# A change to a kernel

A Trainium2 kernel in raw Bass. Each change is traced through the code before it is run; then its result is given, and at the end why.

## The inputs

From the reference program:

~~~python
kernel_name = 'mk_conv_preact_d1_conv_nchw64_12e633'
~~~

The reference program's inputs, by name, type and shape:

~~~text
x: float32 [16, 64, 192, 192]
L0_conv_w1: float32 [8, 16]
L0_conv_b1: float32 [8]
L0_conv_w2: float32 [144, 8]
L0_conv_b2: float32 [144]
L0_conv_lk_filter: float32 [16, 16, 13, 13]
L0_conv_fusion_w: float32 [64, 64]
L0_conv_fusion_b: float32 [64]
~~~

## The kernel

This version passes the check below. Parts that the changes do not touch are left out, as marked.

~~~python
from contextlib import ExitStack
import concourse.bass as bass
from concourse import mybir
F32 = mybir.dt.float32
F16 = mybir.dt.float16
ALU = mybir.AluOpType
ACT = mybir.ActivationFunctionType
AX = mybir.AxisListType
B, C, H, W = 16, 64, 192, 192
ATT = 16
IDT = C - ATT
HID = 8
LK, SK = 13, 3
PH, PW = 4, 2
NQ = H // PH
BY, BM = 4, 4
T = 12
TS = T // 2
P4 = NQ // T
P8 = 2 * P4
NW = W // 4
MW = NW + 1
PIX = P4 * 2 * W
HALF = 2 * W
R = 16
ZROWS = NQ + 1
ZS = 64.0
WS = 1024.0
WF = 48.0
TINY = 1e-30
MID = [(by, m) for by in (1, 2) for m in (0, 1)]
BLOCKS = MID + [(by, m) for by in range(BY) for m in range(-1, BM - 1) if (by, m) not in MID]
NM, NB = len(MID), len(BLOCKS)
NS = NB - NM
NPOS = PH * PW
NT = SK * SK
GN_EPS = 1e-5
EDGE = 6
CHAIN = 32
SCALES_AT = 11
_C = {}
# ... lines 42 to 46 left out
NCONST = _at
def build(nc, x, wbase, consts, tap, out):
    with ExitStack() as ctx:
        def sb(name, shape, dt=F32):
            return ctx.enter_context(nc.sbuf_tensor(name, shape, dt))
        def ps(name, shape):
            return ctx.enter_context(nc.psum_tensor(name, shape, F32))
        def sem(name):
            return ctx.enter_context(nc.semaphore(name))
# ... lines 56 to 124 left out
        same_ready = sem("same_ready")
        conv_done = [sem(f"conv_done{k}") for k in range(3)]
# ... lines 127 to 135 left out
        b_copied = sem("b_copied")
        ab_ready = sem("ab_ready")
        even_ready = sem("even_ready")
        odd_ready = sem("odd_ready")
# ... lines 140 to 142 left out
        z_ready = sem("z_ready")
# ... lines 144 to 153 left out
        mid_ready = sem("mid_ready")
# ... lines 155 to 158 left out
        def c(name):
            a, n = _C[name]
            return cst[:, a:a + n]
        def mid(e):
            n = NM * NPOS
            return m_sum[:, :] if e == 2 else w_mid[:, e * n:(e + 1) * n, :].rearrange("p n m -> p (n m)")
        def same(e):
            return (s_sum if e == 2 else s_base[:, e:e + 1, :]).rearrange("p s n -> p (s n)")
# ... lines 167 to 171 left out
        att_v = x.rearrange("b c (p k l) w -> b k l c p w", k=2, l=2)
        def images(eng, image):
            image(eng, 0, 0, True, False)
            with eng.Fori(0, (B - 2) // 2) as i:
                image(eng, 2 * i + 1, 1, False, False)
                image(eng, 2 * i + 2, 0, False, False)
            image(eng, B - 1, (B - 1) % 2, False, True)
        def wait_apart(eng, waited, count):
            eng.wait_ge(waited, count)
            eng.sem_inc(apart, 1)
        def parts_of_x():
# ... lines 183 to 186 left out
        def _(sp):
            def load_x(b, t, slot, landed, before=None):
                if before is not None:
                    wait_apart(sp, landed, before)
                for k, part, ch in parts_of_x():
                    sp.dma_start(xr[part, bass.ds(slot, 1), :].rearrange("c s (p n) -> c (s p) n", p=P4),
                                 x_v[bass.ds(b, 1), k, ch, bass.ds(P4 * t, P4), :].rearrange("b c p n -> (b c) p n")
                                 ).then_inc(landed, 16)
            def store(b, t, slot, m):
                wait_apart(sp, out_ready, m + 1)
                for k, part, ch in parts_of_x():
                    sp.dma_start(out_v[bass.ds(b, 1), k, ch, bass.ds(P4 * t, P4), :].rearrange("b c p n -> (b c) p n"),
                                 xr[part, bass.ds(slot, 1), :].rearrange("c s (p n) -> c (s p) n", p=P4)
                                 ).then_inc(x_store, 16)
                wait_apart(sp, x_store, 64 * (m + 1))
            base_v = wbase.rearrange("p (e k) -> p e k", e=2)
            sp.dma_start(m_base[:, :, :, :].rearrange("p e k m -> p e (k m)"), base_v[:, :, 0:NM * 128]).then_inc(base_load, 16)
            sp.dma_start(s_base, base_v[:, :, NM * 128:]).then_inc(base_load, 16)
            for m in range(T):
                load_x(0, m, m, x_first[m % 4], 64 * (m // 4) if m >= 4 else None)
            for k in range(R - T):
                if k == 1:
                    sp.wait_ge(same_ready, 3)
                load_x(1, k, T + k, x_load[k % 2], 64 * (k // 2) if k >= 2 else None)
            with sp.Fori(0, B - 2) as b:
                with sp.Fori(0, 4) as g:
                    for u in range(2):
                        m = b * T + g * 2 + u
                        store(b, g * 2 + u, m % R, m)
                        load_x(b + 1, g * 2 + u + 4, m % R, x_load[u], 64 * (6 * b + g + 2))
                with sp.Fori(0, 2) as g:
                    for u in range(2):
                        m = b * T + 8 + g * 2 + u
                        store(b, 8 + g * 2 + u, m % R, m)
                        load_x(b + 2, g * 2 + u, m % R, x_load[u], 64 * (6 * b + g + 6))
            b = B - 2
            for t in range(8):
                store(b, t, (b * T + t) % R, b * T + t)
                load_x(b + 1, t + 4, (b * T + t) % R, x_load[t % 2], 64 * (6 * b + t // 2 + 2))
            for t in range(8, T):
                store(b, t, (b * T + t) % R, b * T + t)
            with sp.Fori(0, T) as t:
                m = (B - 1) * T + t
                store(B - 1, t, m % R, m)
            sp.wait_ge(x_store, 64 * B * T)
# ... lines 232 to 238 left out
        def z_wide_parts(t):
            return [(q0, n, r0, [(0, 128)] if parts[0] == (0, 64) else parts) for q0, n, r0, parts in z_parts(t)]
        SETUP = 14
        @block.gpsimd
        def _(pool):
            def load_att(b, t, par, s):
                if s is not None:
                    pool.wait_ge(z_norm, s - 1)
                for ix in range(PW):
                    for h in range(2):
                        if isinstance(t, int) and t == 0:
                            p0, n, r0 = 0, 5 + h, 1 - h
                        elif isinstance(t, int) and t == T - 1:
                            p0, n, r0 = 45 + h, 3 - h, 0
                        else:
                            p0, n, r0 = P4 * t + 1 + h, P4, 0
                        at = 64 * ix + 32 * h
                        for l in range(2):
                            pool.dma_start(raw[at + 16 * l:at + 16 * l + 16, par, r0:r0 + n, :],
                                           att_v[bass.ds(b, 1), 1 - h, l, 0:ATT, bass.ds(p0, n), :]
                                           .rearrange("b c p w -> (b c) p w")).then_inc(att_load[par], 16)
            load_att(0, 0, 0, None)
            load_att(0, 1, 1, None)
            pool.wait_ge(setup_chain, SETUP)
            nc.gpsimd.partition_all_reduce(magmax[:, :], mags[:, :], 128, bass.bass_isa.ReduceOp.max).then_inc(setup_max, 1)
            def largest(b):
                wait_apart(pool, prep_dve, CHAIN * b + 19)
                nc.gpsimd.partition_all_reduce(wmax[:, :], kmax[:, :], 128,
                                               bass.bass_isa.ReduceOp.max).then_inc(max_ready, 1)
            def middle_blocks(b):
                wait_apart(pool, prep_dve, CHAIN * b + 21)
                nc.gpsimd.tensor_tensor(w_mid[:, :, :],
                                        vtap[:, :].rearrange("p (n o) -> p n o", o=1).to_broadcast([128, 2 * NM * NPOS, ATT]),
                                        c("delta").rearrange("p (o m) -> p o m", o=1).to_broadcast([128, 2 * NM * NPOS, ATT]),
                                        ALU.mult).then_inc(mid_made, 1)
                pool.wait_ge(mid_made, 3 * b + 1)
                nc.gpsimd.tensor_tensor(w_mid[:, :, :], w_mid[:, :, :],
                                        m_base[:, :, :, :].rearrange("p e k (n m) -> p (e k n) m", m=ATT),
                                        ALU.add).then_inc(mid_made, 1)
                pool.wait_ge(mid_made, 3 * b + 2)
                nc.gpsimd.tensor_tensor(m_sum[:, :], mid(0), mid(1), ALU.add).then_inc(mid_made, 1)
            def image(eng, b, par, first, last):
                with eng.Fori(1, T // 2 - 1) as j:
                    for u in range(2):
                        load_att(b, 2 * j + u, u, b * T + 2 * j + u)
                for t in (T - 2, T - 1):
                    load_att(b, t, t % 2, b * T + t)
                if not last:
                    for t in (0, 1):
                        load_att(b + 1, t, t, (b + 1) * T + t)
                    largest(b + 1)
                    middle_blocks(b + 1)
            largest(0)
            middle_blocks(0)
            images(pool, image)
        @block.scalar
        def _(act):
            act.dma_start(cst[:, :], consts).then_inc(const_load, 16)
            act.dma_start(taps[:, :, :], tap.rearrange("p (n t) -> p n t", t=NT)).then_inc(const_load, 16)
            def evacuate(g, par):
                act.wait_ge(fuse_done, g + 1)
                nc.scalar.activation(fus[:, :, 0:HALF], fus[:, :, 0:HALF], ACT.Identity,
                                     bias=c("fb"), scale=unscale[:, par:par + 1]).then_inc(fused_ready, 1)
            def identity_part(g, par):
                for h in range(P4):
                    if not (isinstance(g, int) and g == 0):
                        act.wait_ge(f_split, P4 * g + h - 3)
                    src = xr[0:96, bass.ds(g % R, 1), h * HALF:(h + 1) * HALF].rearrange("p s n -> p (s n)")
                    nc.scalar.activation(f_z[:, h, :], src, ACT.Identity,
                                         bias=shf[0:96, par, 0:1], scale=scl[0:96, par, 0:1]).then_inc(f_norm, 1)
            def conv_part(g, h, s, e):
                act.wait_ge((even_ready, odd_ready)[e], s + 1)
                if h == 0 and e == 0 and not (isinstance(g, int) and g == 0):
                    act.wait_ge(fuse_done, g - 1)
                y = (y_even, y_odd)[e]
                for j in range(4):
                    last = nc.scalar.activation(place(f_hi[:, h, :], j, e), y[32 * j:32 * j + 32, P4 * h:P4 * h + P4, :], ACT.Copy)
                last.then_inc(f_conv, 1)
            def move_a(s, par):
                act.wait_ge(conv_done[0], s + 1)
                if not (isinstance(s, int) and s == 0):
                    act.wait_ge(f_ready, 2 * s)
                a = conv[:, 0, 0:P8 * MW].rearrange("p (a n) -> p a n", a=P8)
                nc.scalar.activation(y_odd[0:64, :, :], a[64:128, :, 0:NW], ACT.Copy, scale=cscale[64:128, par:par + 1])
                nc.scalar.activation(y_odd[64:128, :, :], a[0:64, :, 1:MW], ACT.Copy,
                                     scale=cscale[0:64, par:par + 1]).then_inc(a_moved, 1)
            def copy_b(s, par):
                act.wait_ge(conv_done[1], s + 1)
                nc.scalar.activation(y_even[:, :, :], conv[:, 1, 0:P8 * NW].rearrange("p (a n) -> p a n", a=P8), ACT.Copy,
                                     scale=cscale[:, par:par + 1]).then_inc(b_copied, 1)
            def z_piece(t, par, ipar, s):
                act.wait_ge(att_load[par], 128 * ((s - par) // 2 + 1) if isinstance(s, int) else (s - par) * 64 + 128)
                if not (isinstance(s, int) and s == 0):
                    act.wait_ge(z_ready, s)
                for q0, n, r0, parts in z_parts(t):
                    for a, b in parts:
                        j0 = 2 if a < 64 else 0
                        last = nc.scalar.activation(z_f[a:b, r0:r0 + n, j0:j0 + W], raw[a:b, par, r0:r0 + n, :], ACT.Identity,
                                                    bias=shf[a:b, ipar, 1:2], scale=scl[a:b, ipar, 1:2])
                last.then_inc(z_norm, 1)
                act.wait_ge(z_norm, s + 1)
                for q0, n, r0, parts in z_wide_parts(t):
                    for a, b in parts:
                        for e in range(2):
                            nc.scalar.activation(z_hi[a:b, e, bass.ds(q0, n), :], z_f[a:b, r0:r0 + n, e:4 * MW:4], ACT.Copy)
                act.wait_ge(z_added, s + 1)
                for q0, n, r0, parts in z_wide_parts(t):
                    for a, b in parts:
                        last = nc.scalar.activation(z_hi[a:b, 2, bass.ds(q0, n), :], z_sum[a:b, r0:r0 + n, :], ACT.Copy)
                last.then_inc(z_high, 1)
            def prep_root(b):
                act.wait_ge(prep_dve, CHAIN * b + 4)
                nc.scalar.activation(root[:, :], vg[:, :], ACT.Sqrt).then_inc(root_ready, 1)
            def prep_hidden(b):
                act.wait_ge(prep_dve, CHAIN * b + 14)
                nc.scalar.activation(hid[:, :], hpre[:, :], ACT.Gelu).then_inc(hid_ready, 1)
            def high_of(b, e, s):
                act.wait_ge(mid_made, 3 * b + (3 if e == 2 else 2))
                if s is not None:
                    act.wait_ge(conv_done[e], s)
                nc.scalar.activation(w_hi[:, e, 0:NM, :].rearrange("p k m -> p (k m)"), mid(e), ACT.Copy,
                                     scale=wscale[:, 0:1]).then_inc(mid_high, 1)
            def high_of_fusion(b, par):
                act.wait_ge(prep_dve, CHAIN * b + CHAIN)
                nc.scalar.activation(a_hi[:, par, :], c("fw"), ACT.Copy, scale=avec[:, 0:1]).then_inc(a_high, 1)
            def image(eng, b, par, first, last):
                def step(t):
                    s = b * TS + t
                    at = t if isinstance(t, int) else None
                    old = 1 - par if at == 0 else par
                    begin = first and at == 0
                    ahead = at == TS - 1 and not last
                    if not begin:
                        conv_part(2 * s - 2, 0, s - 1, 1)
                        conv_part(2 * s - 1, 1, s - 1, 0)
                        conv_part(2 * s - 1, 1, s - 1, 1)
                    if at == 0 and not first:
                        high_of(b, 2, s)
                        high_of_fusion(b, par)
                    if at != TS - 1:
                        z_piece(2 * t + 2, 0, par, 2 * s + 2)
                    if not begin:
                        evacuate(2 * s - 2, old)
                    identity_part(2 * s, par)
                    if ahead:
                        prep_root(b + 1)
                    move_a(s, par)
                    if at != TS - 1:
                        z_piece(2 * t + 3, 1, par, 2 * s + 3)
                    elif not last:
                        act.wait_ge(prep_dve, CHAIN * (b + 1) + SCALES_AT)
                        z_piece(0, 0, 1 - par, 2 * s + 2)
                        z_piece(1, 1, 1 - par, 2 * s + 3)
                        copy_b(s, par)
                        evacuate(2 * s - 1, par)
                        prep_hidden(b + 1)
                    identity_part(2 * s + 1, par)
                    if not begin and not ahead:
                        evacuate(2 * s - 1, old)
                    if not ahead:
                        copy_b(s, par)
                    else:
                        high_of(b + 1, 0, s + 1)
                        high_of(b + 1, 1, s + 1)
                    conv_part(2 * s, 0, s, 0)
                step(0)
                with eng.Fori(1, TS - 2) as t:
                    step(t)
                step(TS - 2)
                step(TS - 1)
            for e in range(3):
                act.wait_ge(setup_chain, SETUP + (7 if e == 2 else 6))
                nc.scalar.activation(w_hi[:, e, NM:NB, :].rearrange("p k m -> p (k m)"), same(e), ACT.Copy,
                                     scale=wscale[:, 0:1]).then_inc(same_high, 1)
            act.wait_ge(zeroed, 9)
            prep_root(0)
            act.wait_ge(prep_dve, SCALES_AT)
            for k in range(2):
                z_piece(k, k, 0, k)
            prep_hidden(0)
            for e in range(3):
                high_of(0, e, None)
            high_of_fusion(0, 0)
            images(act, image)
            steps, lpar = B * TS, (B - 1) % 2
            conv_part(2 * steps - 2, 0, steps - 1, 1)
            conv_part(2 * steps - 1, 1, steps - 1, 0)
            conv_part(2 * steps - 1, 1, steps - 1, 1)
# ... lines 427 to 429 left out
        def _(dve):
            def residual(g):
                dve.wait_ge(fused_ready, g + 1)
                dst = xr[:, bass.ds(g % R, 1), :].rearrange("p s (a n) -> p (s a) n", a=P4)
                nc.vector.tensor_tensor(dst, dst, fus[:, :, 0:HALF], ALU.add).then_inc(out_ready, 1)
            def identity_split(g, k):
                if not (isinstance(g, int) and g < 2):
                    dve.wait_ge(fuse_done, g - 1)
                for h in range(P4 + 1):
                    if h < P4:
                        dve.wait_ge(f_norm, P4 * g + h + 1)
                        nc.vector.tensor_copy(f_hi[0:96, k, h * HALF:(h + 1) * HALF], f_z[:, h, :]).then_inc(f_cast, 1)
                    if h > 0:
                        at = slice((h - 1) * HALF, h * HALF)
                        dve.wait_ge(f_cast, P4 * g + h)
                        nc.vector.tensor_tensor(f_lo[0:96, k, at], f_z[:, h - 1, :], f_hi[0:96, k, at],
                                                ALU.subtract).then_inc(f_split, 1)
            def conv_low(g, h, e):
                dve.wait_ge(f_conv, 2 * g + e + 1)
                y = (y_even, y_odd)[e]
                for j in range(4):
                    last = nc.vector.tensor_tensor(place(f_lo[:, h, :], j, e), y[32 * j:32 * j + 32, P4 * h:P4 * h + P4, :],
                                                   place(f_hi[:, h, :], j, e), ALU.subtract)
                if e == 1:
                    last.then_inc(f_ready, 1)
            def even_columns(s, par):
                dve.wait_ge(a_moved, s + 1)
                dve.wait_ge(b_copied, s + 1)
                nc.vector.tensor_tensor(y_odd[:, :, :], y_odd[:, :, :], y_even[:, :, :], ALU.add).then_inc(ab_ready, 1)
                dve.wait_ge(ab_ready, s + 1)
                a = conv[:, 0, 0:P8 * MW].rearrange("p (a n) -> p a n", a=P8)[:, :, 0:NW]
                nc.vector.scalar_tensor_tensor(out=y_even[:, :, :], in0=a, scalar=cscale[:, par:par + 1], in1=y_even[:, :, :],
                                               op0=ALU.mult, op1=ALU.add).then_inc(even_ready, 1)
            def odd_columns(s, par):
                dve.wait_ge(conv_done[2], s + 1)
                dve.wait_ge(even_ready, s + 1)
                nc.vector.scalar_tensor_tensor(out=y_odd[:, :, :], in0=conv[:, 2, 0:P8 * NW].rearrange("p (a n) -> p a n", a=P8),
                                               scalar=cscale[:, par:par + 1], in1=y_odd[:, :, :],
                                               op0=ALU.mult, op1=ALU.subtract).then_inc(odd_ready, 1)
            def z_split(t, s):
                dve.wait_ge(z_norm, s + 1)
                for q0, n, r0, parts in z_wide_parts(t):
                    for a, b in parts:
                        last = nc.vector.tensor_tensor(z_sum[a:b, r0:r0 + n, :], z_f[a:b, r0:r0 + n, 1:4 * MW:4],
                                                       z_f[a:b, r0:r0 + n, 2:4 * MW:4], ALU.add)
                last.then_inc(z_added, 1)
                dve.wait_ge(z_high, s + 1)
                dve.wait_ge(z_added, s + 1)
                for q0, n, r0, parts in z_wide_parts(t):
                    for a, b in parts:
                        rows = bass.ds(q0, n)
                        for e in range(2):
                            nc.vector.tensor_tensor(z_lo[a:b, e, rows, :], z_f[a:b, r0:r0 + n, e:4 * MW:4],
                                                    z_hi[a:b, e, rows, :], ALU.subtract)
                        last = nc.vector.tensor_tensor(z_lo[a:b, 2, rows, :], z_sum[a:b, r0:r0 + n, :],
                                                       z_hi[a:b, 2, rows, :], ALU.subtract)
                last.then_inc(z_ready, 1)
            def statistics(t, m, landed, count):
                dve.wait_ge(landed, count)
                for n in range(3):
                    nc.vector.bn_stats(stats[:, bass.ds(3 * t + n, 1), :].rearrange("p s n -> p (s n)"),
                                       xr[:, bass.ds(m % R, 1), 512 * n:512 * n + 512].rearrange("p s n -> p (s n)")
                                       ).then_inc(stat_done, 1)
            linked = [0]
            def link_of(b, first):
                linked[0] = first
                def link(ins):
                    ins.then_inc(prep_dve, 1)
                    linked[0] += 1
                    dve.wait_ge(prep_dve, CHAIN * b + linked[0])
                return link
            def prepare_mean(b):
                link = link_of(b, 0)
                wait_apart(dve, stat_done, 3 * T * b + 3 * T)
                link(nc.vector.bn_aggr(st[:, 0:2], stats[:, :, :].rearrange("p s n -> p (s n)")))
            def prepare_variance(b):
                link = link_of(b, 1)
                dve.wait_ge(group_mean, b + 1)
                link(nc.vector.tensor_tensor(st[:, 2:3], st[:, 0:1], small[:, 0:1], ALU.subtract))
                link(nc.vector.scalar_tensor_tensor(out=st[:, 3:4], in0=st[:, 2:3], scalar=st[:, 2:3], in1=st[:, 1:2],
                                                    op0=ALU.mult, op1=ALU.add))
                dve.wait_ge(group_stats, b + 1)
                link(nc.vector.tensor_scalar(vg[:, :], small[:, 7:12:4], GN_EPS, None, ALU.add))
            def prepare_scales(b, par):
                link = link_of(b, 4)
                dve.wait_ge(root_ready, b + 1)
                link(nc.vector.reciprocal(rstd[:, :], root[:, :]))
                link(nc.vector.tensor_tensor(newt[:, :], rstd[:, :], rstd[:, :], ALU.mult))
                link(nc.vector.tensor_tensor(newt[:, :], newt[:, :], vg[:, :], ALU.mult))
                link(nc.vector.tensor_scalar(newt[:, :], newt[:, :], -0.5, 1.5, ALU.mult, ALU.add))
                link(nc.vector.tensor_tensor(rstd[:, :], rstd[:, :], newt[:, :], ALU.mult))
                link(nc.vector.tensor_scalar(scl[:, par, :], rstd[:, :], ZS, None, ALU.mult))
                link(nc.vector.scalar_tensor_tensor(out=shf[:, par, :], in0=small[:, 4:9:4], scalar=-1.0, in1=scl[:, par, :],
                                                    op0=ALU.mult, op1=ALU.mult))
                link(nc.vector.tensor_tensor(pooled[:, :], small[:, 14:15], rstd[:, 1:2], ALU.mult))
                link(nc.vector.tensor_scalar(pw1[:, :], c("w1"), pooled[:, 0:1], None, ALU.mult))
            def prepare_kernel(b):
                link = link_of(b, 13)
                dve.wait_ge(hidden_pre, b + 1)
                link(nc.vector.tensor_tensor(hpre[:, :], small[:, 16:16 + HID], c("b1"), ALU.add))
                dve.wait_ge(hid_ready, b + 1)
                link(nc.vector.tensor_tensor(kprod[:, :, :], c("w2").rearrange("p (t j) -> p t j", j=HID),
                                             hid[:, :].rearrange("p (o j) -> p o j", o=1).to_broadcast([128, NT, HID]), ALU.mult))
                link(nc.vector.tensor_reduce(kern[:, :], kprod[:, :, :], AX.X, ALU.add))
                link(nc.vector.tensor_tensor(kern[:, :], kern[:, :], c("b2"), ALU.add))
                link(nc.vector.tensor_reduce(kmax[:, :], kern[:, :], AX.X, ALU.max, apply_absolute_value=True))
                link(nc.vector.tensor_tensor(kmax[:, :], kmax[:, :], lkmax[:, :], ALU.max))
                link(nc.vector.tensor_tensor(vprod[:, :, :], taps[:, :, :],
                                             kern[:, :].rearrange("p (o t) -> p o t", o=1).to_broadcast([128, 2 * NM * NPOS, NT]),
                                             ALU.mult))
                link(nc.vector.tensor_reduce(vtap[:, :], vprod[:, :, :], AX.X, ALU.add))
            def prepare_results(b, par):
                link = link_of(b, 21)
                dve.wait_ge(max_ready, b + 1)
                link(nc.vector.tensor_scalar(wsafe[:, :], wmax[:, :], TINY, None, ALU.max))
                link(nc.vector.tensor_scalar(avec[:, :], wsafe[:, :], c("rows")[:, 0:1], c("rows")[:, 1:2], ALU.mult, ALU.add))
                link(nc.vector.scalar_tensor_tensor(out=fscale[:, 0:1], in0=wsafe[:, :], scalar=magmax[:, 1:2], in1=magmax[:, 0:1],
                                                    op0=ALU.mult, op1=ALU.max))
                link(nc.vector.tensor_scalar(fscale[:, 0:1], fscale[:, 0:1], TINY, None, ALU.max))
                link(nc.vector.reciprocal(fscale[:, 1:2], fscale[:, 0:1]))
                link(nc.vector.tensor_scalar(fscale[:, 1:2], fscale[:, 1:2], WS, None, ALU.mult))
                link(nc.vector.tensor_tensor(avec[:, :], avec[:, :], fscale[:, 1:2], ALU.mult))
                link(nc.vector.tensor_scalar(unscale[:, par:par + 1], fscale[:, 0:1], 1.0 / WS, None, ALU.mult))
                link(nc.vector.tensor_tensor(wsafe[:, :], wsafe[:, :], wscale[:, :], ALU.mult))
                link(nc.vector.reciprocal(wsafe[:, :], wsafe[:, :]))
                link(nc.vector.tensor_scalar(cscale[:, par:par + 1], wsafe[:, :], 1.0 / ZS, None, ALU.mult))
            def low_of(b, e):
                dve.wait_ge(mid_high, 3 * b + e + 1)
                nc.vector.scalar_tensor_tensor(out=w_lo[:, e, 0:NM, :].rearrange("p k m -> p (k m)"),
                                               in0=mid(e), scalar=wscale[:, 0:1],
                                               in1=w_hi[:, e, 0:NM, :].rearrange("p k m -> p (k m)"),
                                               op0=ALU.mult, op1=ALU.subtract).then_inc(mid_ready, 1)
            def low_of_fusion(b, par):
                dve.wait_ge(a_high, b + 1)
                nc.vector.scalar_tensor_tensor(out=a_lo[:, par, :], in0=c("fw"), scalar=avec[:, 0:1], in1=a_hi[:, par, :],
                                               op0=ALU.mult, op1=ALU.subtract).then_inc(a_ready, 1)
            def image(eng, b, par, first, last):
                def stat(t):
                    odd = (t if isinstance(t, int) else stat_odd[0]) % 2
                    count = 64 * (6 * b + (t - odd) // 2 + 1) if isinstance(t, int) else 64 * (6 * b + 1) + 32 * (t - odd)
                    statistics(t, (b + 1) * T + t, x_load[odd], count)
                stat_odd = [0]
                def step(t):
                    s = b * TS + t
                    at = t if isinstance(t, int) else None
                    begin = first and at == 0
                    ahead = at == TS - 1 and not last
                    if not begin:
                        conv_low(2 * s - 2, 0, 1)
                        if at == 0:
                            identity_split(2 * s - 1, 1)
                        conv_low(2 * s - 1, 1, 0)
                        conv_low(2 * s - 1, 1, 1)
                    if at == 0 and not first:
                        low_of(b, 2)
                        low_of_fusion(b, par)
                    if ahead:
                        stat(2 * t + 1)
                        prepare_mean(b + 1)
                    if at != TS - 1:
                        z_split(2 * t + 2, 2 * s + 2)
                    if not begin:
                        residual(2 * s - 2)
                    if not last and at != TS - 1:
                        stat_odd[0] = 0
                        stat(2 * t)
                    if ahead:
                        prepare_variance(b + 1)
                        prepare_scales(b + 1, 1 - par)
                    identity_split(2 * s, 0)
                    if ahead:
                        z_split(0, 2 * s + 2)
                        z_split(1, 2 * s + 3)
                        even_columns(s, par)
                        residual(2 * s - 1)
                        prepare_kernel(b + 1)
                    else:
                        if at != TS - 1:
                            z_split(2 * t + 3, 2 * s + 3)
                        if not last:
                            stat_odd[0] = 1
                            stat(2 * t + 1)
                    if not ahead:
                        if not begin:
                            residual(2 * s - 1)
                        even_columns(s, par)
                    if ahead:
                        low_of(b + 1, 0)
                        low_of(b + 1, 1)
                        prepare_results(b + 1, 1 - par)
                    else:
                        if at == TS - 2 and not last:
                            stat(T - 2)
                        identity_split(2 * s + 1, 1)
                    conv_low(2 * s, 0, 0)
                    odd_columns(s, par)
                step(0)
                with eng.Fori(1, TS - 2) as t:
                    step(t)
                step(TS - 2)
                step(TS - 1)
            nc.vector.memset(z_f[:, :, :], 0.0).then_inc(zeroed, 1)
            for q, h in ((0, 0), (ZROWS - 1, 1)):
# ... lines 633 to 641 left out
            def magnitude(out_, in_):
                setup(nc.vector.scalar_tensor_tensor(out=out_, in0=in_, scalar=-1.0, in1=in_, op0=ALU.mult, op1=ALU.max))
# ... lines 644 to 672 left out
            def low_of_same(e):
                dve.wait_ge(same_high, e + 1)
                nc.vector.scalar_tensor_tensor(out=w_lo[:, e, NM:NB, :].rearrange("p k m -> p (k m)"), in0=same(e),
                                               scalar=wscale[:, 0:1], in1=w_hi[:, e, NM:NB, :].rearrange("p k m -> p (k m)"),
                                               op0=ALU.mult, op1=ALU.subtract).then_inc(same_ready, 1)
            for t in range(T):
                statistics(t, t, x_first[t % 4], 64 * (t // 4 + 1))
            prepare_mean(0)
            low_of_same(0)
            prepare_variance(0)
            prepare_scales(0, 0)
            low_of_same(1)
            for k in range(2):
                z_split(k, k)
            low_of_same(2)
            prepare_kernel(0)
            for e in range(3):
                low_of(0, e)
            prepare_results(0, 0)
            low_of_fusion(0, 0)
            images(dve, image)
            steps = B * TS
            conv_low(2 * steps - 2, 0, 1)
            conv_low(2 * steps - 1, 1, 0)
            conv_low(2 * steps - 1, 1, 1)
            residual(2 * steps - 2)
            residual(2 * steps - 1)
        @block.tensor
        def _(pe):
            def group_means(b):
                pe.wait_ge(prep_dve, CHAIN * b + 1)
                nc.tensor.matmul(small[:, 0:1], c("gx"), st[:, 0:1], start=True, stop=True).then_inc(group_mean, 1)
            def group_all(b):
                pe.wait_ge(prep_dve, CHAIN * b + 3)
                for n, m in enumerate(("gx", "ga", "ca")):
                    last = nc.tensor.matmul(small[:, 4 + 4 * n:8 + 4 * n], c(m), st[:, :], start=True, stop=True)
                last.then_inc(group_stats, 1)
            def generator(b):
                pe.wait_ge(prep_dve, CHAIN * b + 13)
                nc.tensor.matmul(small[:, 16:16 + HID], c("ones"), pw1[:, :], start=True, stop=True).then_inc(hidden_pre, 1)
            def convolve(e, t, s, between):
                at = t if isinstance(t, int) else None
                wide = MW if e == 0 else NW
                out = conv[:, e, 0:P8 * wide].rearrange("p (a n) -> p a n", a=P8)
                whole = (0, 0) if at == TS - 1 else (BY - 1, 0)
                order = [BLOCKS.index(whole)] + [k for k in range(NM, NB) if BLOCKS[k] != whole] + list(range(NM))
                for i, k in enumerate(order):
                    if i in between:
                        between[i]()
                    by, m = BLOCKS[k]
                    n0, n1 = max(0, -m), min(wide, MW - m)
                    a0 = 1 if by == 0 and at == 0 else 0
                    a1 = P8 - 1 if by == BY - 1 and at == TS - 1 else P8
                    rows = bass.ds(P8 * t + by - 1 + a0, a1 - a0)
                    for n, (w, z) in enumerate(((w_hi, z_hi), (w_hi, z_lo), (w_lo, z_hi))):
                        last = nc.tensor.matmul(out[:, a0:a1, n0:n1], w[:, e, k, :], z[:, e, rows, n0 + m:n1 + m],
                                                start=(i == 0 and n == 0), stop=(i == NB - 1 and n == 2))
                last.then_inc(conv_done[e], 1)
            def fuse(g, k, par):
                pe.wait_ge(f_ready, g + 1)
                if not (isinstance(g, int) and g == 0):
                    pe.wait_ge(out_ready, g)
                for a in range(P4):
                    for n, (w, f) in enumerate(((a_hi, f_hi), (a_hi, f_lo), (a_lo, f_hi))):
                        last = nc.tensor.matmul(fus[:, a, 0:HALF], w[:, par, :], f[:, k, a * HALF:(a + 1) * HALF],
                                                start=(n == 0), stop=(n == 2))
                last.then_inc(fuse_done, 1)
            def image(eng, b, par, first, last):
                def step(t):
                    s = b * TS + t
                    at = t if isinstance(t, int) else None
                    old = 1 - par if at == 0 else par
                    in_a, in_b, in_c = {}, {}, {}
                    if not (first and at == 0):
                        in_a[13] = lambda: fuse(2 * s - 2, 0, old)
                        in_b[13] = lambda: fuse(2 * s - 1, 1, old)
                    if at == TS - 1 and not last:
                        in_b[0] = lambda: group_means(b + 1)
                        in_b[4] = lambda: group_all(b + 1)
                        in_b[11] = lambda: generator(b + 1)
                    if first and at == 0:
                        in_a[0] = lambda: pe.wait_ge(same_ready, 1)
                        in_b[0] = lambda: pe.wait_ge(same_ready, 2)
                        in_c[0] = lambda: pe.wait_ge(same_ready, 3)
                    if at == 0:
                        in_a[NS] = lambda: wait_apart(pe, mid_ready, 3 * b + 1)
                        in_b[NS] = lambda: wait_apart(pe, mid_ready, 3 * b + 2)
                        in_c[NS] = lambda: wait_apart(pe, mid_ready, 3 * b + 3)
                    pe.wait_ge(z_ready, 2 * s + 2)
                    if not (first and at == 0):
                        pe.wait_ge(even_ready, s)
                    convolve(0, t, s, in_a)
                    if not (first and at == 0):
                        pe.wait_ge(b_copied, s)
                    convolve(1, t, s, in_b)
                    if not (first and at == 0):
                        pe.wait_ge(odd_ready, s)
                    convolve(2, t, s, in_c)
                    if at == 0:
                        wait_apart(pe, a_ready, b + 1)
                step(0)
                with eng.Fori(1, TS - 2) as t:
                    step(t)
                step(TS - 2)
                step(TS - 1)
            pe.wait_ge(setup_chain, 1)
            nc.tensor.matmul(small[:, 16:16 + HID], c("ones"), abs1[:, :], start=True, stop=True).then_inc(bound_sum, 1)
            group_means(0)
            group_all(0)
            generator(0)
            images(pe, image)
            fuse(B * T - 2, 0, (B - 1) % 2)
            fuse(B * T - 1, 1, (B - 1) % 2)
def layouts(x, w1, b1, w2, b2, lk, fw, fb):
    import numpy as np
    ix, iy, ci = np.meshgrid(np.arange(PW), np.arange(PH), np.arange(ATT), indexing="ij")
    ix, iy, ci = ix.ravel(), iy.ravel(), ci.ravel()
    ox, oyl, oyh, co = np.meshgrid(np.arange(PW), np.arange(2), np.arange(2), np.arange(ATT), indexing="ij")
    ox, oy, co = ox.ravel(), (2 * oyh + oyl).ravel(), co.ravel()
    wbase = np.zeros((128, 2, NB, 128), lk.dtype)
    tap = np.zeros((128, 2, NM, NPOS, NT), np.float16)
    for e in range(2):
        for k, (by, m) in enumerate(BLOCKS):
            ky = PH * by + iy[:, None] - oy[None, :]
            kx = 2 * (2 * m + ix[:, None] - ox[None, :] + 2) + e
# ... lines 798 to 808 left out
    cc = np.concatenate([np.tile(np.arange(ATT, C), 2), np.tile(np.arange(ATT), 2)])
# ... lines 810 to 831 left out
def kernel(**inputs):
# ... lines 833 to 839 left out
    args = [nc.dram_tensor(n, a.shape, mybir.dt.from_np(a.dtype), kind="ExternalInput").ap() for n, a in arrays.items()]
    out = nc.dram_tensor("out", (B, C, H, W), F32, kind="ExternalOutput").ap()
# ... lines 842 to 845 left out
~~~

## The check

Each version is built for the chip and then run in the instruction-level simulator with its race detector on. The run must end, and the outputs must be finite and agree with the reference within bounds. A version can fail by a data race, a semaphore race, a deadlock, NaN or inf, wrong values, a read of memory that it has not written, or a refusal by the build. The simulator fills memory that was never written with NaN and refuses most reads of bytes that still belong to an earlier tile.

## Change 1, to the kernel above

~~~diff
--- before.py
+++ after.py
@@ -278,16 +278,18 @@
                 pool.wait_ge(mid_made, 3 * b + 2)
                 nc.gpsimd.tensor_tensor(m_sum[:, :], mid(0), mid(1), ALU.add).then_inc(mid_made, 1)
             def image(eng, b, par, first, last):
-                with eng.Fori(1, T // 2 - 1) as j:
+                load_att(b, 3, 1, b * T + 3)
+                with eng.Fori(2, T // 2 - 1) as j:
                     for u in range(2):
                         load_att(b, 2 * j + u, u, b * T + 2 * j + u)
                 for t in (T - 2, T - 1):
                     load_att(b, t, t % 2, b * T + t)
                 if not last:
-                    for t in (0, 1):
-                        load_att(b + 1, t, t, (b + 1) * T + t)
+                    for t in range(3):
+                        load_att(b + 1, t, t % 2, (b + 1) * T + t)
                     largest(b + 1)
                     middle_blocks(b + 1)
+            load_att(0, 2, 0, 2)
             largest(0)
             middle_blocks(0)
             images(pool, image)
@@ -373,33 +375,38 @@
                         conv_part(2 * s - 1, 1, s - 1, 0)
                         conv_part(2 * s - 1, 1, s - 1, 1)
                     if at == 0 and not first:
-                        high_of(b, 2, s)
-                        high_of_fusion(b, par)
+                        for e in range(3):
+                            high_of(b, e, s)
+                        evacuate(2 * s - 2, old)
                     if at != TS - 1:
                         z_piece(2 * t + 2, 0, par, 2 * s + 2)
-                    if not begin:
+                    if at != 0:
                         evacuate(2 * s - 2, old)
                     identity_part(2 * s, par)
                     if ahead:
                         prep_root(b + 1)
-                    move_a(s, par)
+                    if at != 0:
+                        move_a(s, par)
                     if at != TS - 1:
                         z_piece(2 * t + 3, 1, par, 2 * s + 3)
                     elif not last:
                         act.wait_ge(prep_dve, CHAIN * (b + 1) + SCALES_AT)
                         z_piece(0, 0, 1 - par, 2 * s + 2)
+                        copy_b(s, par)
                         z_piece(1, 1, 1 - par, 2 * s + 3)
+                        prep_hidden(b + 1)
+                        evacuate(2 * s - 1, par)
+                    if at == 0:
+                        if not first:
+                            high_of_fusion(b, par)
+                        move_a(s, par)
                         copy_b(s, par)
-                        evacuate(2 * s - 1, par)
-                        prep_hidden(b + 1)
+                        if not first:
+                            evacuate(2 * s - 1, old)
                     identity_part(2 * s + 1, par)
-                    if not begin and not ahead:
+                    if at != 0 and not ahead:
                         evacuate(2 * s - 1, old)
-                    if not ahead:
                         copy_b(s, par)
-                    else:
-                        high_of(b + 1, 0, s + 1)
-                        high_of(b + 1, 1, s + 1)
                     conv_part(2 * s, 0, s, 0)
                 step(0)
                 with eng.Fori(1, TS - 2) as t:
@@ -502,12 +509,14 @@
                 link = link_of(b, 0)
                 wait_apart(dve, stat_done, 3 * T * b + 3 * T)
                 link(nc.vector.bn_aggr(st[:, 0:2], stats[:, :, :].rearrange("p s n -> p (s n)")))
-            def prepare_variance(b):
+            def prepare_deviation(b):
                 link = link_of(b, 1)
                 dve.wait_ge(group_mean, b + 1)
                 link(nc.vector.tensor_tensor(st[:, 2:3], st[:, 0:1], small[:, 0:1], ALU.subtract))
                 link(nc.vector.scalar_tensor_tensor(out=st[:, 3:4], in0=st[:, 2:3], scalar=st[:, 2:3], in1=st[:, 1:2],
                                                     op0=ALU.mult, op1=ALU.add))
+            def prepare_variance(b):
+                link = link_of(b, 3)
                 dve.wait_ge(group_stats, b + 1)
                 link(nc.vector.tensor_scalar(vg[:, :], small[:, 7:12:4], GN_EPS, None, ALU.add))
             def prepare_scales(b, par):
@@ -564,11 +573,9 @@
                 nc.vector.scalar_tensor_tensor(out=a_lo[:, par, :], in0=c("fw"), scalar=avec[:, 0:1], in1=a_hi[:, par, :],
                                                op0=ALU.mult, op1=ALU.subtract).then_inc(a_ready, 1)
             def image(eng, b, par, first, last):
-                def stat(t):
-                    odd = (t if isinstance(t, int) else stat_odd[0]) % 2
+                def stat(t, odd):
                     count = 64 * (6 * b + (t - odd) // 2 + 1) if isinstance(t, int) else 64 * (6 * b + 1) + 32 * (t - odd)
                     statistics(t, (b + 1) * T + t, x_load[odd], count)
-                stat_odd = [0]
                 def step(t):
                     s = b * TS + t
                     at = t if isinstance(t, int) else None
@@ -576,51 +583,57 @@
                     ahead = at == TS - 1 and not last
                     if not begin:
                         conv_low(2 * s - 2, 0, 1)
-                        if at == 0:
-                            identity_split(2 * s - 1, 1)
+                    if ahead:
+                        identity_split(2 * s - 1, 1)
+                        stat(T - 1, 1)
+                        prepare_mean(b + 1)
                         conv_low(2 * s - 1, 1, 0)
                         conv_low(2 * s - 1, 1, 1)
-                    if at == 0 and not first:
-                        low_of(b, 2)
-                        low_of_fusion(b, par)
-                    if ahead:
-                        stat(2 * t + 1)
-                        prepare_mean(b + 1)
-                    if at != TS - 1:
-                        z_split(2 * t + 2, 2 * s + 2)
-                    if not begin:
+                        prepare_deviation(b + 1)
                         residual(2 * s - 2)
-                    if not last and at != TS - 1:
-                        stat_odd[0] = 0
-                        stat(2 * t)
-                    if ahead:
                         prepare_variance(b + 1)
                         prepare_scales(b + 1, 1 - par)
-                    identity_split(2 * s, 0)
-                    if ahead:
+                        identity_split(2 * s, 0)
                         z_split(0, 2 * s + 2)
+                        even_columns(s, par)
                         z_split(1, 2 * s + 3)
-                        even_columns(s, par)
+                        prepare_kernel(b + 1)
                         residual(2 * s - 1)
-                        prepare_kernel(b + 1)
                     else:
-                        if at != TS - 1:
+                        if not begin:
+                            identity_split(2 * s - 1, 1)
+                            conv_low(2 * s - 1, 1, 0)
+                            conv_low(2 * s - 1, 1, 1)
+                        if at == 0 and not first:
+                            residual(2 * s - 2)
+                            z_split(2, 2 * s + 2)
+                            for e in range(3):
+                                low_of(b, e)
+                            prepare_results(b, par)
+                        elif at != TS - 1:
+                            z_split(2 * t + 2, 2 * s + 2)
+                        if at != 0:
+                            residual(2 * s - 2)
+                            if not last:
+                                stat(2 * t - 1, 1)
+                        if at == 0:
+                            z_split(3, 2 * s + 3)
+                        identity_split(2 * s, 0)
+                        if at == 0:
+                            even_columns(s, par)
+                            if not first:
+                                low_of_fusion(b, par)
+                                residual(2 * s - 1)
+                        elif at != TS - 1:
                             z_split(2 * t + 3, 2 * s + 3)
                         if not last:
-                            stat_odd[0] = 1
-                            stat(2 * t + 1)
-                    if not ahead:
-                        if not begin:
+                            stat(2 * t, 0)
+                        if at != 0:
                             residual(2 * s - 1)
-                        even_columns(s, par)
-                    if ahead:
-                        low_of(b + 1, 0)
-                        low_of(b + 1, 1)
-                        prepare_results(b + 1, 1 - par)
-                    else:
+                            even_columns(s, par)
                         if at == TS - 2 and not last:
-                            stat(T - 2)
-                        identity_split(2 * s + 1, 1)
+                            stat(T - 3, 1)
+                            stat(T - 2, 0)
                     conv_low(2 * s, 0, 0)
                     odd_columns(s, par)
                 step(0)
@@ -679,6 +692,7 @@
                 statistics(t, t, x_first[t % 4], 64 * (t // 4 + 1))
             prepare_mean(0)
             low_of_same(0)
+            prepare_deviation(0)
             prepare_variance(0)
             prepare_scales(0, 0)
             low_of_same(1)
@@ -693,6 +707,7 @@
             images(dve, image)
             steps = B * TS
             conv_low(2 * steps - 2, 0, 1)
+            identity_split(2 * steps - 1, 1)
             conv_low(2 * steps - 1, 1, 0)
             conv_low(2 * steps - 1, 1, 1)
             residual(2 * steps - 2)
@@ -710,13 +725,14 @@
             def generator(b):
                 pe.wait_ge(prep_dve, CHAIN * b + 13)
                 nc.tensor.matmul(small[:, 16:16 + HID], c("ones"), pw1[:, :], start=True, stop=True).then_inc(hidden_pre, 1)
-            def convolve(e, t, s, between):
+            def convolve(e, t, between, start, end):
                 at = t if isinstance(t, int) else None
                 wide = MW if e == 0 else NW
                 out = conv[:, e, 0:P8 * wide].rearrange("p (a n) -> p a n", a=P8)
                 whole = (0, 0) if at == TS - 1 else (BY - 1, 0)
                 order = [BLOCKS.index(whole)] + [k for k in range(NM, NB) if BLOCKS[k] != whole] + list(range(NM))
-                for i, k in enumerate(order):
+                for i in range(start, end):
+                    k = order[i]
                     if i in between:
                         between[i]()
                     by, m = BLOCKS[k]
@@ -727,7 +743,8 @@
                     for n, (w, z) in enumerate(((w_hi, z_hi), (w_hi, z_lo), (w_lo, z_hi))):
                         last = nc.tensor.matmul(out[:, a0:a1, n0:n1], w[:, e, k, :], z[:, e, rows, n0 + m:n1 + m],
                                                 start=(i == 0 and n == 0), stop=(i == NB - 1 and n == 2))
-                last.then_inc(conv_done[e], 1)
+                if end == NB:
+                    last.then_inc(conv_done[e], 1)
             def fuse(g, k, par):
                 pe.wait_ge(f_ready, g + 1)
                 if not (isinstance(g, int) and g == 0):
@@ -742,34 +759,50 @@
                     s = b * TS + t
                     at = t if isinstance(t, int) else None
                     old = 1 - par if at == 0 else par
-                    in_a, in_b, in_c = {}, {}, {}
-                    if not (first and at == 0):
-                        in_a[13] = lambda: fuse(2 * s - 2, 0, old)
-                        in_b[13] = lambda: fuse(2 * s - 1, 1, old)
-                    if at == TS - 1 and not last:
-                        in_b[0] = lambda: group_means(b + 1)
-                        in_b[4] = lambda: group_all(b + 1)
-                        in_b[11] = lambda: generator(b + 1)
-                    if first and at == 0:
-                        in_a[0] = lambda: pe.wait_ge(same_ready, 1)
-                        in_b[0] = lambda: pe.wait_ge(same_ready, 2)
-                        in_c[0] = lambda: pe.wait_ge(same_ready, 3)
+                    begin = first and at == 0
+                    def old_a():
+                        pe.wait_ge(z_ready, 2 * s + 2)
+                        if begin:
+                            pe.wait_ge(same_ready, 1)
+                        else:
+                            pe.wait_ge(even_ready, s)
+                    def old_b():
+                        if begin:
+                            pe.wait_ge(same_ready, 2)
+                        else:
+                            pe.wait_ge(b_copied, s)
+                    def old_c():
+                        if begin:
+                            pe.wait_ge(same_ready, 3)
+                        else:
+                            pe.wait_ge(odd_ready, s)
+                    def middle(e):
+                        wait_apart(pe, mid_ready, 3 * b + e + 1)
+                        convolve(e, t, {}, NS, NB)
+                    fuse_0, fuse_1 = [(lambda: None) if begin else (lambda k=k: fuse(2 * s - 2 + k, k, old)) for k in range(2)]
                     if at == 0:
-                        in_a[NS] = lambda: wait_apart(pe, mid_ready, 3 * b + 1)
-                        in_b[NS] = lambda: wait_apart(pe, mid_ready, 3 * b + 2)
-                        in_c[NS] = lambda: wait_apart(pe, mid_ready, 3 * b + 3)
-                    pe.wait_ge(z_ready, 2 * s + 2)
-                    if not (first and at == 0):
-                        pe.wait_ge(even_ready, s)
-                    convolve(0, t, s, in_a)
-                    if not (first and at == 0):
-                        pe.wait_ge(b_copied, s)
-                    convolve(1, t, s, in_b)
-                    if not (first and at == 0):
-                        pe.wait_ge(odd_ready, s)
-                    convolve(2, t, s, in_c)
-                    if at == 0:
+                        old_a()
+                        convolve(0, t, {}, 0, NS)
+                        old_b()
+                        convolve(1, t, {8: fuse_0}, 0, NS)
+                        old_c()
+                        convolve(2, t, {6: fuse_1}, 0, 8)
+                        middle(0)
+                        middle(1)
+                        convolve(2, t, {}, 8, NS)
+                        middle(2)
                         wait_apart(pe, a_ready, b + 1)
+                    else:
+                        in_b, in_c = {13: fuse_1}, {}
+                        if at == TS - 1 and not last:
+                            in_b = {4: lambda: group_means(b + 1), 8: lambda: group_all(b + 1), 14: fuse_1}
+                            in_c = {1: lambda: generator(b + 1)}
+                        old_a()
+                        convolve(0, t, {14: fuse_0}, 0, NB)
+                        old_b()
+                        convolve(1, t, in_b, 0, NB)
+                        old_c()
+                        convolve(2, t, in_c, 0, NB)
                 step(0)
                 with eng.Fori(1, TS - 2) as t:
                     step(t)
~~~

### Trace

1. Hunks in order.
- Pool: `load_att(0, 2, 0, 2)` before `largest(0)`; each image starts with tile 3, loops `Fori(2, T // 2 - 1)`, and preloads tiles 0, 1, 2 of the next image. Touches `raw`, `att_load`, `z_norm`.
- ACT `step`: all three `high_of` move to step 0; `evacuate`, `move_a`, `copy_b` and `high_of_fusion` are reordered at step 0 and in the `ahead` step.
- DVE: `prepare_variance` splits in two; `stat` takes `odd`; `identity_split(2s-1,1)` always moves into the following step; `low_of` and `prepare_results` move to step 0; the tail gains an `identity_split`.
- PE: `convolve` takes `start, end`; step 0 interleaves the three groups; fuse, group and generator positions move.

2. Pool. Loads run 2 (before the images), 3, then j=2,3,4 giving 4..9, then 10, 11, then 0, 1, 2 of the next image. No tile is missing or doubled. Can tile 2 overwrite `raw` slot 0 early? `pool.wait_ge(z_norm, s - 1)` with s=2 asks for 1, meaning piece 0 has finished reading. For image 1, s=14 asks for 13, so piece 12 is done. Each load adds 8·16=128; piece 2 waits 128·2=256, and load 2 starts only after piece 0 has met 128, so increments do not mix. `largest(0)` now follows a wait for piece 0, which needs `prep_dve` 11 and nothing from Pool: no cycle.

3. Statistics coverage. Step 0 does tile 0; steps 1..3 do (1,2), (3,4), (5,6); step 4 does 7, 8, 9, 10; step 5 does 11. That is 36 `bn_stats`, matching `3 * T * b + 3 * T`. Count for tile 2t-1, odd=1: 64(6b+1)+32(2t-2) = 64(6b+t), the right load. Tile 9 needs `store(b,5)`, hence `residual(bT+5)`, from step 3; tile 10 needs `residual(bT+6)`, which is `residual(2s-2)` in step 4, issued before it; tile 11 needs `residual(bT+7)`, last in step 4's pair. All come earlier on DVE.

4. Chain numbers. `prepare_deviation` covers links 2 and 3, and `prepare_variance` covers 4, so `group_all` at +3 and `prep_root` at +4 still match. `prepare_kernel` ends at 21 and `prepare_results` at 32; nothing between them links, and the next `prepare_mean` follows in the same image's last step. Counts agree.

5. Does step 0 of image b≥1 deadlock (s=6b)? ACT: conv parts, `high_of`×3, `evacuate(2s-2)`, piece 2, `identity_part(2s)`, piece 3, `high_of_fusion`, `move_a`, `copy_b`, `evacuate(2s-1)`, `identity_part(2s+1)`, `conv_part`. DVE: `conv_low(2s-2)`, split 2s-1, two `conv_low`, `residual(2s-2)`, `z_split(2)`, `low_of`×3, `prepare_results`, `z_split(3)`, split 2s, `even_columns`, `low_of_fusion`, `residual(2s-1)`.
PE reaches `fuse_0` at i=8 of group 1, needing `f_ready` 2s-1, given by the first `conv_low`. `fuse_1` in group 2 needs `f_ready` 2s and `out_ready` 2s-1, which comes from `residual(2s-2)` after `evacuate(2s-2)`; neither needs PE's `middle(e)` calls. `middle(0)` and `middle(1)` need `low_of`, whose `mid_made` comes from Pool after `prep_dve` 32b+21, reached in the previous step. `move_a` and `copy_b` then proceed, `even_columns` follows, and `a_ready` releases PE. The order is acyclic.

6. The `ahead` step. Group means sit at i=4 of group 1, needing split 2s-1 (its `f_norm` is from the previous ACT step), stat 11 and the mean. DVE then waits `group_mean`, does `residual(2s-2)` after ACT's evacuation (`fuse_0` is in group 0), then `group_stats` at i=8. `fuse_1` at 14 has its `out_ready`. ACT's `prep_root` and the scales wait are fed by that chain. `z_split(0)`, then `even_columns`, matches ACT's piece 0, `copy_b`, piece 1. `generator` needs 13, and `prep_hidden` needs 14, given after `z_split(1)`. `residual(2s-1)` needs the later evacuation, and ACT does not wait for it. It runs through.

7. Does deferring split 2s+1 let ACT overwrite `f_z`? `identity_part(2s+2)` waits `f_split` ≥ 4g+h-3, so plane h of 2s+1 must be split; DVE does that early in the next step, before ACT's wait could starve it. In a middle step, e.g. s=2: split 3, conv lows, split 4, with waits `f_norm` 13..16 then 17..20, in the same order as ACT's parts. `f_hi` and `f_lo` plane 1 are guarded by `fuse_done` g-1 in `identity_split`; ACT's `conv_part(2s-1,1,...)` follows last step's `evacuate(2s-3)`, whose wait proves fuse 2s-3 ended. `fuse(2s-1)` waits `f_ready` 2s, raised by a DVE write later than split 2s-1; that split's final write precedes it on the strict FIFO queue, and its cast was waited for through `f_cast`. At the tail, `identity_split(2*steps-1, 1)` precedes the last `conv_low` pair, so no tile is lost.

8. Double-buffered scalars. `prepare_results(b, par)` now runs between image b-1's last two evacuations, which use `unscale[old]`; the columns differ. `move_a` and `copy_b` at step 0 read `cscale[par]` after `high_of_fusion` waited for 32b+32, so the value exists. In image 0 the preamble made them. `avec` was last read by `low_of_fusion(b-1)` and by ACT's `high_of_fusion(b-1)`, whose `a_high` DVE waited on. `a_hi[par]` was last used by image b-2's fusions.

9. Weights: are the middle blocks overwritten under PE? `high_of(b,e,s)` waits `conv_done[e]` ≥ s, all of group e's matmuls of the previous step; `low_of` waits `mid_high` 3b+e+1, in matching order 0,1,2. Pool rewrites `w_mid` only after `prep_dve` 32(b+1)+21, behind `low_of(b,2)` on DVE.

10. PSUM. NS=12, NB=16, so ranges 0..12, 12..16, and 0..8, 8..12, 12..16 for group 2 cover each block once. `start` fires only at i=0; `conv_done` only at end=16. The Trainium skill's PSUM page says an opening matmul clears bits in its own bank and quadrants only; the groups index different `conv[:, e, ...]` slices of 392 or 384 fp32. The declaration of `conv` is left out, though these slices were already separately started groups. The reuse guards `even_ready`, `b_copied` and `odd_ready` at s all stand in `old_a/b/c`. `y_odd` and `y_even` rewrites follow `move_a`'s `f_ready` 2s wait, after both `conv_low(2s-1)`.

11. `place`, `z_parts` and lines 427-429 are not printed and are untouched by the diff. Operands are the same instructions as before on the same engines; the new Python names `prepare_deviation`, `old_a/b/c` and `middle` are defined before use. The riskiest change is moving `prepare_results` and `low_of` past the image boundary while ACT still drains the old image; `prep_dve` at CHAIN·b+CHAIN in `high_of_fusion`, ahead of `move_a`, closes it. No fault was found, so the forecast is a pass.

Verdict before the run: it passes the check (chance of passing: 88 in 100).

### Result

The version passed the check.

## Why change 1 passed

A near version deadlocked:

~~~text
DeadlockException: Deadlock detected!
simulate(): machine quiescent with 6 timeline(s) still parked — deadlock:
  Core 0: DVE waits for ACT, ACT waits for PE, PE waits for DVE.
  The program has branches, so an instruction said to be still to come may never run.
  Core 0: DVE is stuck at I-11995 (FusedRegOps, just before kernel.py:441): fused_ready (Sem121) is 11 and must be >= 12. ACT I-2105 (Activation, kernel.py:302) adds 1 on each pass of its loop, and ACT is stuck in that loop at I-2177; 25 more instructions would add to it.
[cut]
~~~

From that version to this one (the hunks that bear on the fault; 6 others are left out):

~~~diff
--- before.py
+++ after.py
@@ -617,22 +616,23 @@
                             residual(2 * s - 2)
                             if not last:
-                                stat_odd[0] = 1
-                                stat(2 * t - 1)
+                                stat(2 * t - 1, 1)
+                        if at == 0:
+                            z_split(3, 2 * s + 3)
                         identity_split(2 * s, 0)
-                        if at != TS - 1:
+                        if at == 0:
+                            even_columns(s, par)
+                            if not first:
+                                low_of_fusion(b, par)
+                                residual(2 * s - 1)
+                        elif at != TS - 1:
                             z_split(2 * t + 3, 2 * s + 3)
-                        if at == 0 and not first:
-                            prepare_results(b, par)
                         if not last:
-                            stat_odd[0] = 0
-                            stat(2 * t)
-                        if not begin:
+                            stat(2 * t, 0)
+                        if at != 0:
                             residual(2 * s - 1)
-                        even_columns(s, par)
-                        if at == 0 and not first:
-                            low_of_fusion(b, par)
+                            even_columns(s, par)
                         if at == TS - 2 and not last:
-                            stat(T - 3)
-                            stat(T - 2)
+                            stat(T - 3, 1)
+                            stat(T - 2, 0)
                     conv_low(2 * s, 0, 0)
                     odd_columns(s, par)
@@ -787,17 +787,17 @@
                         convolve(1, t, {8: fuse_0}, 0, NS)
                         old_c()
-                        convolve(2, t, {6: fuse_1}, 0, NS // 2)
+                        convolve(2, t, {6: fuse_1}, 0, 8)
                         middle(0)
                         middle(1)
-                        convolve(2, t, {}, NS // 2, NS)
+                        convolve(2, t, {}, 8, NS)
                         middle(2)
                         wait_apart(pe, a_ready, b + 1)
                     else:
-                        in_b, in_c = {11: fuse_1}, {}
+                        in_b, in_c = {13: fuse_1}, {}
                         if at == TS - 1 and not last:
-                            in_b = {2: lambda: group_means(b + 1), 8: lambda: group_all(b + 1), 14: fuse_1}
+                            in_b = {4: lambda: group_means(b + 1), 8: lambda: group_all(b + 1), 14: fuse_1}
                             in_c = {1: lambda: generator(b + 1)}
                         old_a()
-                        convolve(0, t, {11: fuse_0}, 0, NB)
+                        convolve(0, t, {14: fuse_0}, 0, NB)
                         old_b()
                         convolve(1, t, in_b, 0, NB)
~~~

The easiest place to break is the split of `convolve` at step 0. Callbacks now run only where `i in between` holds inside `range(start, end)`, so a key outside the range silently drops its call. By the code, NS = 16 - 4 = 12.

The near version wrote `convolve(2, t, {6: fuse_1}, 0, NS // 2)`, which is `range(0, 6)`. Index 6 falls in the second call, whose dictionary is `{}`. At image 1, step 0 (s=6), `fuse(11)` is therefore never issued.

`evacuate(11)` waits for `fuse_done` 12, which does not come. `fused_ready` stays at 11, and `residual(11)` waits for 12, exactly as the message prints. In that version `low_of_fusion` stood after `residual(2 * s - 1)`, so PE's likely wait is `wait_apart(pe, a_ready, b + 1)`. This closes the message's DVE, ACT, PE cycle.

The passing line `convolve(2, t, {6: fuse_1}, 0, 8)` contains 6, and `convolve(2, t, {}, 8, NS)` takes indices 8 to 11. `fuse_0` at 8 lies inside 0 to 12.

`low_of_fusion` also now precedes `residual(2 * s - 1)`. That move alone, with `fuse_1` still dropped, was not run; `evacuate(11)` would still lack its fusion.

On a chip. No chip run of this version is shown, and a pass in the simulator leaves that open.

The trace in hindsight. The forecast was right. Step 5 decided it by placing `fuse_1` in group 2 and tracing its inputs, but neither it nor step 10 tested key 6 against `range(0, 8)`; of the ranges, step 10 checked block coverage, `start` and `conv_done` only.

Step 2 is false where piece 0 needs "nothing from Pool": it waits for `att_load[0]` 128, raised by Pool's `load_att(0, 0, 0, None)`. That load is issued earlier, as is the `partition_all_reduce` that raises `setup_max`, so its conclusion stands. Step 1 overstates one move: `high_of` and `low_of` for e = 2 already stood at step 0, and only e = 0 and 1 moved there.

Step 10 rested on the left-out declaration of `conv`. Its support, "already separately started groups", is weak: those groups formerly ran one after another, while now three are open together at step 0. The pass settles that in the simulator only.

To carry over. When a loop that fires callbacks by index is split into ranges, check that every callback key lies inside the range of the call that receives it, besides checking that the ranges cover all blocks.
